# A change to a kernel

A Trainium2 kernel in Tile for eight cores. Each change is traced through the code before it is run; then its result is given, and at the end why.

## The reference

~~~python
import numpy as np
import jax
import jax.numpy as jnp
def _softmax(x, axis=-1):
    return jax.nn.softmax(x, axis=axis)
def _gelu(x):
    return jax.nn.gelu(x, approximate=True)
def _silu(x):
    return jax.nn.silu(x)
def _sigmoid(x):
    return jax.nn.sigmoid(x)
def _layernorm(x, axis=-1, eps=1e-05):
    m = jnp.mean(x, axis=axis, keepdims=True)
    v = jnp.var(x, axis=axis, keepdims=True)
    return (x - m) / jnp.sqrt(v + eps)
def _scatter_add(tgt, idx, src, axis=0):
    return tgt.at[idx].add(src)
def _segment_sum(src, seg, n):
    return jax.ops.segment_sum(src, seg, n)
kernel_name = 'mk_seq_postln_d1_jaxref_r4_1a40e1'
def setup_float32(seed: int=0):
    np.random.seed(seed)
    _w = jnp.asarray
    def _L0_attn_setup():
        import jax, jax.numpy as jnp
        import numpy as np
        import math
        B, N, E, D = (4, 2048, 256, 64)
        key = jax.random.key(0)
        kx, kq, kk, kv, ko = jax.random.split(key, 5)
        x = jax.random.normal(kx, (B, N, E), dtype=jnp.float32)
        wq = jnp.sign(jax.random.normal(kq, (D, E), dtype=jnp.float32)) / math.sqrt(E)
        wk = jnp.sign(jax.random.normal(kk, (D, E), dtype=jnp.float32)) / math.sqrt(E)
        wv = jnp.sign(jax.random.normal(kv, (D, E), dtype=jnp.float32)) / math.sqrt(E)
        wo = jnp.sign(jax.random.normal(ko, (E, D), dtype=jnp.float32)) / math.sqrt(D)
        return {'x': x, 'wq': wq, 'wk': wk, 'wv': wv, 'wo': wo}
    _L0_attn_in = _L0_attn_setup()
    def _L0_ffn_setup():
        import jax, jax.numpy as jnp
        import numpy as np
        D_IN, D_HID = (256, 1024)
        def _ternary(key, shape):
            return jax.random.randint(key, shape, -1, 2).astype(jnp.float32)
        def _tlin(x, w, s):
            return jnp.einsum('bsi,oi->bso', x, w) * s
        key = jax.random.key(0)
        ks = jax.random.split(key, 12)
        inv = lambda fan: 1.0 / np.sqrt(fan).astype(np.float32)
        return {'x': jax.random.normal(ks[0], (4, 512, D_IN), dtype=jnp.float32), 'w1_w': _ternary(ks[1], (D_HID, D_IN)), 'w1_s': jax.random.uniform(ks[2], (D_HID,), dtype=jnp.float32) * inv(D_IN), 'w2_w': _ternary(ks[3], (D_HID, D_IN)), 'w2_s': jax.random.uniform(ks[4], (D_HID,), dtype=jnp.float32) * inv(D_IN), 'h1_w': _ternary(ks[5], (D_HID, D_HID)), 'h1_s': jax.random.uniform(ks[6], (D_HID,), dtype=jnp.float32) * inv(D_HID), 'h2_w': _ternary(ks[7], (D_HID, D_HID)), 'h2_s': jax.random.uniform(ks[8], (D_HID,), dtype=jnp.float32) * inv(D_HID), 'w3_w': _ternary(ks[9], (D_IN, D_HID)), 'w3_s': jax.random.uniform(ks[10], (D_IN,), dtype=jnp.float32) * inv(D_HID)}
    _L0_ffn_in = _L0_ffn_setup()
    _d = {'L0_attn_x': _L0_attn_in['x'], 'L0_attn_wq': _L0_attn_in['wq'], 'L0_attn_wk': _L0_attn_in['wk'], 'L0_attn_wv': _L0_attn_in['wv'], 'L0_attn_wo': _L0_attn_in['wo'], 'L0_ffn_w1_w': _L0_ffn_in['w1_w'], 'L0_ffn_w1_s': _L0_ffn_in['w1_s'], 'L0_ffn_w2_w': _L0_ffn_in['w2_w'], 'L0_ffn_w2_s': _L0_ffn_in['w2_s'], 'L0_ffn_h1_w': _L0_ffn_in['h1_w'], 'L0_ffn_h1_s': _L0_ffn_in['h1_s'], 'L0_ffn_h2_w': _L0_ffn_in['h2_w'], 'L0_ffn_h2_s': _L0_ffn_in['h2_s'], 'L0_ffn_w3_w': _L0_ffn_in['w3_w'], 'L0_ffn_w3_s': _L0_ffn_in['w3_s']}
    _x0 = _d['L0_attn_x']
    _d['L0_attn_x'] = jax.random.normal(jax.random.fold_in(jax.random.key(0), 1), (1, 4096, 256), dtype=_x0.dtype)
    del _x0
    return _d
def reference_float32(L0_attn_x, L0_attn_wq, L0_attn_wk, L0_attn_wv, L0_attn_wo, L0_ffn_w1_w, L0_ffn_w1_s, L0_ffn_w2_w, L0_ffn_w2_s, L0_ffn_h1_w, L0_ffn_h1_s, L0_ffn_h2_w, L0_ffn_h2_s, L0_ffn_w3_w, L0_ffn_w3_s):
    def _L0_attn_ref(x, wq, wk, wv, wo):
        import jax, jax.numpy as jnp
        import numpy as np
        import math
        B, N, E, D = (4, 2048, 256, 64)
        Q = jnp.einsum('bne,de->bnd', x, wq)
        K = jnp.einsum('bne,de->bnd', x, wk)
        V = jnp.einsum('bne,de->bnd', x, wv)
        energy = jnp.einsum('bnd,bne->bde', K, V)
        context = jnp.einsum('bnd,bde->bne', Q, energy)
        context = context * jnp.asarray(math.sqrt(3.0 / D), dtype=context.dtype)
        out = jnp.einsum('bnd,ed->bne', context, wo)
        return out
    def _L0_ffn_ref(x, w1_w, w1_s, w2_w, w2_s, h1_w, h1_s, h2_w, h2_s, w3_w, w3_s):
        import jax, jax.numpy as jnp
        import numpy as np
        D_IN, D_HID = (256, 1024)
        def _ternary(key, shape):
            return jax.random.randint(key, shape, -1, 2).astype(jnp.float32)
        def _tlin(x, w, s):
            return jnp.einsum('bsi,oi->bso', x, w) * s
        h = jax.nn.silu(_tlin(x, w1_w, w1_s)) * _tlin(x, w2_w, w2_s)
        h = jax.nn.gelu(_tlin(h, h1_w, h1_s), approximate=False)
        h = jax.nn.gelu(_tlin(h, h2_w, h2_s), approximate=False)
        return _tlin(h, w3_w, w3_s)
    x = L0_attn_x
    x = _layernorm(x + _L0_attn_ref(x, L0_attn_wq, L0_attn_wk, L0_attn_wv, L0_attn_wo), axis=-1)
    x = _layernorm(x + _L0_ffn_ref(x, L0_ffn_w1_w, L0_ffn_w1_s, L0_ffn_w2_w, L0_ffn_w2_s, L0_ffn_h1_w, L0_ffn_h1_s, L0_ffn_h2_w, L0_ffn_h2_s, L0_ffn_w3_w, L0_ffn_w3_s), axis=-1)
    return x
_drawn_inputs = setup_float32
def setup_float32(seed=0):
    import zlib
    import numpy as np
    out = dict(_drawn_inputs(seed))
    spreads = {}
    factors = {'L0_ffn_w1_w': 8.0,
     'L0_ffn_w1_s': 8.0,
     'L0_ffn_w2_w': 8.0,
     'L0_ffn_w2_s': 8.0,
     'L0_ffn_h1_w': 8.0,
     'L0_ffn_h1_s': 8.0,
     'L0_ffn_h2_w': 8.0,
     'L0_ffn_h2_s': 8.0,
     'L0_ffn_w3_w': 8.0,
     'L0_ffn_w3_s': 8.0}
    for name, (base, spread) in spreads.items():
        noise = np.random.default_rng([zlib.crc32(name.encode()), seed]).standard_normal(out[name].shape)
        drawn = base * np.exp(spread * noise) if base else spread * noise
        out[name] = jnp.asarray(drawn.astype(out[name].dtype))
    for name, factor in factors.items():
        out[name] = (out[name] * factor).astype(out[name].dtype)
    return out
def setup_inputs():
    return {k: jnp.asarray(v).astype(jnp.bfloat16) for k, v in setup_float32(0).items()}
def reference(**inputs):
    out = reference_float32(**{k: v.astype(jnp.float32) for k, v in inputs.items()})
    return jax.tree.map(lambda v: v.astype(jnp.bfloat16), out)
~~~

## The kernel

This version passes the check below.

~~~python
import math
from contextlib import ExitStack
import concourse.bass as bass
from concourse import mybir
from concourse.libnrt import PhysicalAddress, get_dma_mask_from_physical, logical_to_physical_core_id
BF = mybir.dt.bfloat16
F32 = mybir.dt.float32
ACT = mybir.ActivationFunctionType
ALU = mybir.AluOpType
ENG = mybir.EngineType
ALL8 = ("core_a", "core_b", "hbm")
GROUPS = [list(range(8))]
EPS = 1e-5
EPS_COLUMNS = (0.0184326171875, 0.047119140625)
PIECES = [(0, 2), (2, 1), (3, 1)]
PARTS = [
    (0, [1, 2, 3, 4, 5, 6, 7], False, [1, 1, 1, 1, 1, 2]),
    (1, [1, 2, 3, 4, 5, 6, 7], False, [7]),
    (2, [1, 2], False, [2]),
    (2, [3, 4], True, [2]),
    (2, [5, 6], False, [2]),
    (2, [7], False, [1]),
]
def input_shard_spec():
    return {
        "L0_attn_x": (None, ALL8, None),
        "L0_ffn_w1_w": (ALL8, None),
        "L0_ffn_w2_w": (ALL8, None),
        "L0_ffn_h1_w": (ALL8, None),
        "L0_ffn_h2_w": (ALL8, None),
        "L0_ffn_w3_w": (None, ALL8),
    }
def kernel(tc, ins, outs):
    nc = tc.nc
    with ExitStack() as ctx:
        _body(ctx, tc, nc, ins, outs[0])
def _body(ctx, tc, nc, ins, out):
    sb = ctx.enter_context(tc.sbuf_pool(name="sb", bufs=1))
    hp = ctx.enter_context(tc.sbuf_pool(name="hp", bufs=3))
    ps = ctx.enter_context(tc.psum_pool(name="ps", bufs=1))
    banks = ps.tile([128, 8, 512], F32, name="banks")
    def bank(i, dt=F32):
        return banks[:, i, :] if dt == F32 else banks[:, i, :].bitcast(dt)
    def tile(name, shape, dt=BF):
        return sb.tile(shape, dt, name=name, tag=name)
    x_sb = tile("x_sb", [128, 4, 256])
    wkv = tile("wkv", [128, 2, 128])
    wq = tile("wq", [128, 128])
    wo = tile("wo", [128, 2, 128])
    w12 = tile("w12", [128, 2, 256])
    h1n = tile("h1n", [128, 1024])
    h2n = tile("h2n", [128, 1024])
    w3n = tile("w3n", [128, 2, 128])
    sc_in = tile("sc_in", [128, 128])
    w3sc = tile("w3sc", [128, 2])
    x_in = ins["L0_attn_x"][0, :, :].rearrange("(p t) e -> p t e", t=4)
    nc.sync.dma_start(out=x_sb[:, 0:2], in_=x_in[:, 0:2])
    nc.gpsimd.dma_start(out=wkv[:, 1], in_=ins["L0_attn_wk"].rearrange("a (c e) -> (a c) e", c=2))
    nc.sync.dma_start(out=wkv[:, 0], in_=ins["L0_attn_wv"].rearrange("a (c e) -> (a c) e", c=2))
    nc.sync.dma_start(out=x_sb[:, 2:4], in_=x_in[:, 2:4])
    nc.sync.dma_start(out=wo[:, :, 0:64], in_=ins["L0_attn_wo"].rearrange("(c p) d -> p c d", p=128))
    nc.sync.dma_start(out=wq[:], in_=ins["L0_attn_wq"].rearrange("a (c e) -> (a c) e", c=2))
    nc.sync.dma_start(out=w12[:, 0], in_=ins["L0_ffn_w1_w"][:, :])
    nc.sync.dma_start(out=w12[:, 1], in_=ins["L0_ffn_w2_w"][:, :])
    nc.sync.dma_start(out=h1n[:], in_=ins["L0_ffn_h1_w"][:, :])
    nc.sync.dma_start(out=h2n[:], in_=ins["L0_ffn_h2_w"][:, :])
    nc.sync.dma_start(out=w3n[:], in_=ins["L0_ffn_w3_w"].rearrange("(c p) k -> p c k", p=128))
    nc.sync.dma_start(out=w3sc[:], in_=ins["L0_ffn_w3_s"].rearrange("(c p) -> p c", p=128))
    e_all = tile("e_all", [128, 5, 64])
    w12_all = tile("w12_all", [128, 8, 512])
    h1_all = tile("h1_all", [128, 8, 1024])
    h2_all = tile("h2_all", [128, 8, 1024])
    w3_all = tile("w3_all", [128, 8, 256])
    fins = [tile(f"fin{i}", [128, len(ranks), PIECES[p][1] * 256]) for i, (p, ranks, _, _) in enumerate(PARTS)]
    shared = [e_all[:], w12_all[:], h1_all[:], h2_all[:], w3_all[:]] + [f[:] for f in fins]
    ctx.enter_context(tc.manual_schedule(engines={ENG.PE, ENG.DVE, ENG.Activation, ENG.Pool}))
    zero = tile("zero", [128, 512])
    nc.vector.memset(zero[:], 0.0)
    eps = tile("eps", [128, 1], F32)
    nc.vector.memset(eps[:], EPS)
    mhalf = tile("mhalf", [128, 1], F32)
    nc.vector.memset(mhalf[:], -0.5)
    warm = tile("warm", [128, 1], F32)
    nc.scalar.activation(warm[:], eps[:], ACT.Sqrt)
    ident = tile("ident", [128, 128])
    nc.vector.memset(ident[:], 0.0)
    nc.gpsimd.affine_select(out=ident[:], in_=ident[:], pattern=[[-1, 128]], compare_op=ALU.not_equal,
                            fill=1.0, base=0, channel_multiplier=1)
    cen = tile("cen", [128, 2, 256])
    nc.vector.memset(cen[:], -1.0 / 256)
    for c in range(2):
        nc.gpsimd.affine_select(out=cen[:, c], in_=cen[:, c], pattern=[[-1, 256]], compare_op=ALU.not_equal,
                                fill=255.0 / 256, base=128 * c, channel_multiplier=1)
    spread = tile("spread", [128, 4, 128])
    nc.vector.memset(spread[:], 0.0)
    nc.gpsimd.affine_select(out=spread[:].rearrange("q h (r d) -> q h r d", r=8), in_=spread[:].rearrange("q h (r d) -> q h r d", r=8),
                            pattern=[[-16, 4], [0, 8], [-1, 16]], compare_op=ALU.not_equal, fill=1.0, base=0, channel_multiplier=1)
    nc.vector.memset(sc_in[:], 0.0)
    nc.vector.memset(wo[:, :, 64:128], 0.0)
    wqT = tile("wqT", [128, 128, 2])
    nc.vector.memset(wqT[:, 64:128], 0.0)
    nc.vector.memset(e_all[:, 4, :], 0.0)
    b_sb = tile("b_sb", [128, 256])
    nc.vector.memset(b_sb[64:128, :], 0.0)
    pid = nc.sync.partition_id()
    cc = ctx.enter_context(tc.collective(replica_groups=GROUPS, shared_outs=shared, sems=4 + len(PARTS)))
    for i, k in enumerate(["w1_s", "w2_s", "h1_s", "h2_s"]):
        nc.gpsimd.dma_start(out=sc_in[i * 8 : i * 8 + 8, :], in_=ins["L0_ffn_" + k].rearrange("(m p) -> m p", p=128))
    def gather(sem, every, mine, repeat="R p f -> S p R f"):
        inc = cc.remote_dma_broadcast_einops(every, mine, remote_sem=sem, repeat=repeat)
        cc.wait_inc(sem, inc, acquire=[every])
    def dummy(n, i):
        p = bank(i)
        for _ in range(n):
            nc.tensor.matmul(p, lhsT=zero[:, 0:128], rhs=zero[:], start=True, stop=True)
    dummy(4, 7)
    xT = tile("xT", [128, 2, 512])
    wkvT = tile("wkvT", [128, 128, 2])
    def x_transpose(t):
        p = bank(t, BF)
        for c in range(2):
            nc.tensor.transpose(p[:, c * 128 : (c + 1) * 128], x_sb[:, t, c * 128 : (c + 1) * 128], ident[:])
        copy = nc.vector.tensor_copy if t % 2 == 0 else nc.scalar.copy
        copy(xT[:, :, t * 128 : (t + 1) * 128], p[:, 0:256].rearrange("p (c r) -> p c r", c=2))
    x_transpose(0)
    x_transpose(1)
    p = bank(4, BF)
    for w in range(2):
        nc.tensor.transpose(p[:, w * 128 : (w + 1) * 128], wkv[:, w], ident[:])
    nc.vector.tensor_copy(wkvT[:].rearrange("p k c -> p (k c)"), p[:, 0:256])
    x_transpose(2)
    x_transpose(3)
    kv = tile("kv", [128, 4, 128])
    def kv_rows(t, p):
        for c in range(2):
            nc.tensor.matmul(p, lhsT=xT[:, c, t * 128 : (t + 1) * 128], rhs=wkvT[:, :, c], start=(c == 0), stop=(c == 1))
    for t in range(4):
        p = bank((6, 7, 0, 1)[t])[:, 0:128]
        kv_rows(t, p)
        copy = nc.vector.tensor_copy if t % 2 == 0 else nc.scalar.copy
        copy(kv[:, t], p)
    woc = tile("woc", [128, 256])
    p = bank(3)[:, 0:256]
    for c in range(2):
        nc.tensor.matmul(p, lhsT=wo[:, c, :], rhs=cen[:, c, :], start=(c == 0), stop=(c == 1))
    nc.scalar.mul(woc[:], p, math.sqrt(3.0 / 64))
    e_ps = banks[:, 2, 0:64]
    for t in range(4):
        nc.tensor.matmul(e_ps, lhsT=kv[:, t, :], rhs=kv[:, t, 64:128], start=(t == 0), stop=(t == 3))
    e_sb = tile("e_sb", [64, 64])
    nc.vector.tensor_copy(e_sb[:], e_ps[0:64, :])
    gather(cc.sems[0], e_all[:, 0:4, :], e_sb[:].rearrange_multi_partition("(h p) a -> h p a", p=16), "R h p a -> S (R p) h a")
    p = bank(5, BF)[:, 0:128]
    nc.tensor.transpose(p, wq[:], ident[:])
    nc.scalar.copy(wqT[:, 0:64].rearrange("p k c -> p (k c)"), p)
    w12_mine = tile("w12_mine", [128, 512])
    for w, copy in enumerate((nc.vector.tensor_copy, nc.scalar.copy)):
        p = bank((4, 7)[w], BF)
        for c in range(2):
            nc.tensor.transpose(p[:, c * 128 : (c + 1) * 128], w12[:, w, c * 128 : (c + 1) * 128], ident[:])
        copy(w12_mine[:, w * 256 : (w + 1) * 256], p[:, 0:256])
    gather(cc.sems[1], w12_all[:], w12_mine[:])
    w3s = tile("w3s", [128, 2, 128])
    nc.gpsimd.tensor_tensor(w3s[:], w3n[:], w3sc[:].rearrange("p (c o) -> p c o", o=1).to_broadcast([128, 2, 128]), ALU.mult)
    woR = tile("woR", [128, 4, 256])
    for hi in range(4):
        p = bank((6, 3, 0, 1)[hi])[:, 0:256]
        nc.tensor.matmul(p, lhsT=spread[:, hi], rhs=woc[:], start=True, stop=True)
        copy = nc.vector.tensor_copy if hi % 2 == 0 else nc.scalar.copy
        copy(woR[:, hi], p)
    qT = tile("qT", [128, 512])
    for half, copy in enumerate((nc.vector.tensor_copy, nc.scalar.copy)):
        rows = slice(half * 256, half * 256 + 256)
        p = bank((5, 6)[half])[:, 0:256]
        for c in range(2):
            nc.tensor.matmul(p, lhsT=wqT[:, :, c], rhs=xT[:, c, rows], start=(c == 0), stop=(c == 1))
        copy(qT[:, rows], p)
    y_ps = [bank(i) for i in (4, 7, 0, 1)]
    def y_from_x(t):
        for c in range(2):
            nc.tensor.matmul(y_ps[t][:, 0:256], lhsT=xT[:, c, t * 128 : (t + 1) * 128], rhs=cen[:, c, :],
                             start=(c == 0), stop=False)
    b_ps = [bank(2), bank(3)]
    for hi in range(4):
        for i in range(2):
            nc.tensor.matmul(b_ps[i][:, 0:128], lhsT=e_all[:, hi : hi + 2, :].rearrange("p h a -> p (h a)"),
                             rhs=woR[:, hi, i * 128 : (i + 1) * 128], start=(hi == 0), stop=(hi == 3))
    nc.vector.tensor_copy(b_sb[0:64, 0:128], b_ps[0][0:64, 0:128])
    nc.scalar.copy(b_sb[0:64, 128:256], b_ps[1][0:64, 0:128])
    def y_from_attention(t):
        nc.tensor.matmul(y_ps[t][:, 0:256], lhsT=qT[:, t * 128 : (t + 1) * 128], rhs=b_sb[:], start=False, stop=True)
    y_from_x(0)
    y_from_x(1)
    for t in (0, 1):
        y_from_attention(t)
    h1_ps = bank(6, BF)
    for k in range(8):
        nc.tensor.transpose(h1_ps[:, k * 128 : (k + 1) * 128], h1n[:, k * 128 : (k + 1) * 128], ident[:])
    for t in (2, 3):
        y_from_x(t)
    for t in (2, 3):
        y_from_attention(t)
    s_ps = bank(3, BF)[:, 512:640]
    nc.tensor.transpose(s_ps, sc_in[:], ident[:])
    h2_ps = bank(5, BF)
    def h2_transposes(ks):
        for k in ks:
            nc.tensor.transpose(h2_ps[:, k * 128 : (k + 1) * 128], h2n[:, k * 128 : (k + 1) * 128], ident[:])
    h2_transposes(range(2))
    x1T = tile("x1T", [128, 2, 512])
    y_sb = tile("y_sb", [128, 2, 256])
    diag = tile("diag", [128, 2, 128])
    x1 = tile("x1", [128, 4, 256])
    mv = tile("mv", [128, 4, 2], F32)
    sd = tile("sd", [128, 4], F32)
    rs = tile("rs", [128, 4], F32)
    scale = tile("scale", [128, 32], F32)
    def squares(t):
        junk = hp.tile([128, 256], BF, name="junk")
        nc.scalar.activation(junk[:], y_ps[t][:, 0:256], ACT.Square, scale=1.0 / 16, accum_out=mv[:, t, 1:2])
    def statistics(t):
        st = hp.tile([128, 6], F32, name="st")
        nc.vector.bn_stats(st[:], y_ps[t][:, 0:256])
        return st
    def moments(t, st):
        nc.vector.bn_aggr(mv[:, t, :], st[:])
    def scaled(t, engine):
        if engine is nc.vector:
            nc.vector.tensor_scalar(x1[:, t], y_ps[t][:, 0:256], rs[:, t : t + 1], None, ALU.mult)
        else:
            nc.scalar.mul(x1[:, t], y_ps[t][:, 0:256], rs[:, t : t + 1])
    def scaled_transposes(t):
        for c in (1, 0):
            nc.tensor.matmul(banks[:, 2 + c, t * 128 : (t + 1) * 128], lhsT=y_sb[:, t, c * 128 : (c + 1) * 128],
                             rhs=diag[:, t], start=True, stop=True)
    def scaled_copies(t):
        for c, copy in ((1, nc.vector.tensor_copy), (0, nc.scalar.copy)):
            copy(x1T[:, c, t * 128 : (t + 1) * 128], banks[:, 2 + c, t * 128 : (t + 1) * 128])
    def transposes():
        for c in (1, 0):
            for t in range(2):
                nc.tensor.transpose(bank(c, BF)[:, t * 128 : (t + 1) * 128], x1[:, 2 + t, c * 128 : (c + 1) * 128], ident[:])
    def x1T_copies(copies):
        for c in (1, 0):
            copies[c](x1T[:, c, 256:512], bank(c, BF)[:, 0:256])
    h = tile("h", [128, 8, 512])
    up_banks = [4, 7, 2, 3, 6, 4, 7, 0, 1, 2, 3, 6, 4, 7, 0, 1]
    def up_matmuls(half, m, first=0, n=256):
        p = bank(up_banks[half * 8 + m]).rearrange("p (w r) -> p w r", w=2)
        for w, c in ((0, 1), (1, 1), (0, 0), (1, 0)):
            nc.tensor.matmul(p[:, w, first : first + n], lhsT=w12_all[:, m, (w * 2 + c) * 128 : (w * 2 + c + 1) * 128],
                             rhs=x1T[:, c, half * 256 + first : half * 256 + first + n],
                             start=(first == 0 and w == 0 and c == 1), stop=(first + n == 256 and w == 1 and c == 0))
        return p
    def up_gate(half, m, p):
        s = hp.tile([128, 256], BF, name="silu")
        nc.scalar.activation(s[:], p[:, 0], ACT.Silu, scale=scale[:, m : m + 1])
        nc.vector.scalar_tensor_tensor(h[:, m, half * 256 : half * 256 + 256], p[:, 1], scale[:, 8 + m : 9 + m], s[:],
                                       ALU.mult, ALU.mult)
    h1_mine = tile("h1_mine", [128, 1024])
    x1e = tile("x1e", [128, 2, 129])
    nc.gpsimd.memset(x1e[:, 0, 128:129], EPS_COLUMNS[0])
    nc.gpsimd.memset(x1e[:, 1, 128:129], EPS_COLUMNS[1])
    for t in range(2):
        squares(t)
        nc.scalar.activation(sd[:, t : t + 1], mv[:, t, 1:2], ACT.Sqrt, bias=eps[:])
        if t == 0:
            nc.vector.tensor_copy(y_sb[:, 1], y_ps[1][:, 0:256])
            nc.vector.tensor_copy(y_sb[:, 0], y_ps[0][:, 0:256])
    nc.vector.reciprocal(rs[:, 0:1], sd[:, 0:1])
    nc.vector.tensor_scalar(diag[:, 0], ident[:], rs[:, 0:1], None, ALU.mult)
    nc.vector.reciprocal(rs[:, 1:2], sd[:, 1:2])
    nc.vector.tensor_scalar(diag[:, 1], ident[:], rs[:, 1:2], None, ALU.mult)
    scaled_transposes(0)
    w3_ps = bank(0)[:, 256:512]
    for c in range(2):
        nc.tensor.matmul(w3_ps, lhsT=w3s[:, c, :], rhs=cen[:, c, :], start=(c == 0), stop=(c == 1))
    scaled_copies(0)
    scaled_transposes(1)
    scaled_copies(1)
    h2_transposes(range(2, 4))
    for m in range(2):
        up_matmuls(0, m, 0, 128)
    h2_transposes(range(4, 8))
    up = [up_matmuls(0, m, 128, 128) for m in range(2)]
    st = statistics(2)
    moments(2, st)
    nc.scalar.activation(warm[:], eps[:], ACT.Silu)
    w3_mine = tile("w3_mine", [128, 256])
    st = statistics(3)
    nc.vector.tensor_copy(w3_mine[:], w3_ps)
    moments(3, st)
    nc.vector.tensor_scalar(sd[:, 2:4], mv[:, 2:4, 1], EPS, None, ALU.add)
    nc.vector.tensor_copy(scale[:], s_ps[:, 0:32])
    nc.vector.tensor_copy(h1_mine[:], h1_ps)
    nc.gpsimd.tensor_tensor(rs[:, 2:4], sd[:, 2:4], mhalf[:].to_broadcast([128, 2]), ALU.pow)
    gather(cc.sems[2], h1_all[:], h1_mine[:])
    w3_inc = cc.remote_dma_broadcast_einops(w3_all[:], w3_mine[:], remote_sem=cc.sems[3], repeat="R p f -> S p R f")
    scaled(3, nc.vector)
    up += [up_matmuls(0, m) for m in range(2, 5)]
    up_gate(0, 0, up[0])
    scaled(2, nc.scalar)
    nc.gpsimd.tensor_copy(x1e[:, :, 0:128], x1[:, 3].rearrange("p (c e) -> p c e", c=2))
    transposes()
    up_gate(0, 1, up[1])
    x1T_copies((nc.vector.tensor_copy, nc.scalar.copy))
    up_gate(0, 2, up[2])
    up_gate(0, 3, up[3])
    up_gate(0, 4, up[4])
    for t in range(2):
        nc.gpsimd.tensor_scalar(x1[:, t], y_sb[:, t], rs[:, t : t + 1], None, ALU.mult)
    for m in range(5, 8):
        up_gate(0, m, up_matmuls(0, m))
    h2_mine = tile("h2_mine", [128, 1024])
    for m in range(8):
        up_gate(1, m, up_matmuls(1, m))
        if m in (1, 4):
            o = (m // 4) * 512
            nc.vector.tensor_copy(h2_mine[:, o : o + 512], h2_ps[:, o : o + 512])
    h2_inc = cc.remote_dma_broadcast_einops(h2_all[:], h2_mine[:], remote_sem=cc.sems[3], repeat="R p f -> S p R f")
    cc.wait_inc(cc.sems[3], w3_inc + h2_inc, acquire=[w3_all[:], h2_all[:]])
    pool_pid = nc.gpsimd.partition_id()
    g1 = tile("g1", [128, 8, 512])
    def mid(m):
        p = bank((2, 3, 6, 4)[m % 4])
        for k in range(8):
            nc.tensor.matmul(p, lhsT=h1_all[:, m, k * 128 : (k + 1) * 128], rhs=h[:, k], start=(k == 0), stop=(k == 7))
        nc.scalar.activation(g1[:, m], p, ACT.Gelu, scale=scale[:, 16 + m : 17 + m])
    for m in range(8):
        mid(m)
    g2 = tile("g2", [128, 8, 512])
    o_sb = tile("o_sb", [128, 4, 256])
    fout = out[0].rearrange("(r p t) e -> p r t e", r=8, p=128)
    def low(piece, m):
        t0, n = PIECES[piece]
        rows = slice(t0 * 128, (t0 + n) * 128)
        p = bank(m % 4)
        for k in range(8):
            nc.tensor.matmul(p[:, 0 : n * 128], lhsT=h2_all[:, m, k * 128 : (k + 1) * 128], rhs=g1[:, k, rows],
                             start=(k == 0), stop=(k == 7))
        nc.scalar.activation(g2[:, m, rows], p[:, 0 : n * 128], ACT.Gelu, scale=scale[:, 24 + m : 25 + m])
    def down(t, last):
        cols = slice(t * 128, (t + 1) * 128)
        y, n = (banks[:, 4:6, 0:129], 128) if last else (banks[:, 6 + t % 2 : 7 + t % 2, 0:256], 256)
        parts = [(y[:, i, 0:n], i * n) for i in range(256 // n)]
        if last:
            for i in range(2):
                nc.tensor.matmul(y[:, i], lhsT=ident[:], rhs=x1e[:, i], start=True, stop=False)
        for k in range(8):
            for p, o in parts:
                nc.tensor.matmul(p, lhsT=g2[:, k, cols], rhs=w3_all[:, k, o : o + n], start=(k == 0 and not last), stop=(k == 7))
        var = hp.tile([128, 2], F32, name="var")
        rstd = hp.tile([128, 1], F32, name="rstd")
        if last:
            junk = hp.tile([128, 2, 129], BF, name="junk2")
            nc.scalar.activation(junk[:], y, ACT.Square, scale=1.0 / 16, accum_out=var[:, 1:2])
        else:
            full = hp.tile([128, 256], F32, name="full")
            nc.vector.tensor_tensor(full[:], parts[0][0], x1[:, t], ALU.add)
            parts = [(full[:], 0)]
            st = hp.tile([128, 6], F32, name="st")
            nc.vector.bn_stats(st[:], full[:])
            nc.vector.bn_aggr(var[:], st[:])
            nc.vector.tensor_scalar(var[:, 1:2], var[:, 1:2], EPS, None, ALU.add)
        nc.gpsimd.tensor_tensor(rstd[:], var[:, 1:2], mhalf[:], ALU.pow)
        for i, (p, o) in enumerate(parts):
            dst = o_sb[:, t, o : o + n]
            if i == 0:
                nc.vector.tensor_scalar(dst, p, rstd[:], None, ALU.mult)
            else:
                nc.scalar.mul(dst, p, rstd[:])
    def send(piece):
        t0, n = PIECES[piece]
        mine = o_sb[:, t0 : t0 + n].rearrange("p t e -> p (t e)")
        nc.sync.dma_start(out=fout[:, 0, t0 : t0 + n, :], in_=o_sb[:, t0 : t0 + n, :], cond=(pid == 0))
        groups = [i for i, part in enumerate(PARTS) if part[0] == piece]
        for arm in tc.SwitchCoreId([ENG.Pool], n=512):
            rank = arm.logical % 8
            for i in groups:
                ranks = PARTS[i][1]
                if rank == 0:
                    cc.wait_inc(cc.sems[4 + i], sum(_route(arm, r)[1] for r in ranks), acquire=[fins[i][:]])
                elif rank in ranks:
                    to, _, mask = _route(arm, rank)
                    cc.remote_dma(fins[i][:, rank - ranks[0], :], mine, remote_sem=cc.sems[4 + i], pid=to.pnc,
                                  routing_id=to.rid, dma_engine_mask=mask)
        for i in groups:
            _, ranks, on_pool, stores = PARTS[i]
            queue, core = (nc.gpsimd, pool_pid) if on_pool else (nc.sync, pid)
            first = 0
            for count in stores:
                r = ranks[first]
                queue.dma_start(out=fout[:, r : r + count, t0 : t0 + n, :],
                                in_=fins[i][:, first : first + count].rearrange("p r (t e) -> p r t e", e=256), cond=(core == 0))
                first += count
    last = len(PIECES) - 1
    for piece in range(last + 1):
        for m in range(8):
            low(piece, m)
            if m == 0 and piece:
                t0, n = PIECES[piece - 1]
                for t in range(t0, t0 + n):
                    down(t, False)
                send(piece - 1)
    t0, n = PIECES[last]
    for t in range(t0, t0 + n):
        down(t, True)
    send(last)
def _route(arm, rank):
    first = arm.logical - arm.logical % 8
    here = logical_to_physical_core_id(first + rank, arm.node_id_4, trn_type="TRN2")
    there = logical_to_physical_core_id(first, arm.node_id_4, trn_type="TRN2")
    mask = get_dma_mask_from_physical(here, there)
    return PhysicalAddress.from_phys(there, node_id=arm.node_id_4), bin(mask).count("1"), mask
~~~

## The check

Each version is built for the chip and then run in the instruction-level simulator with its race detector on. The run must end, and the outputs must be finite and agree with the reference within bounds. A version can fail by a data race, a semaphore race, a deadlock, NaN or inf, wrong values, a read of memory that it has not written, or a refusal by the build. The simulator fills memory that was never written with NaN and refuses most reads of bytes that still belong to an earlier tile. Tile gives a tile its slot at its first write; tiles of one tag take their slots in the order in which the code first writes them, while other ready work may be reordered; a deadlock over slots is found when the kernel is built. The race detector takes semaphore waits and drains, with what follows from them, as order. Queue order serves between TensorE's matmuls and transposes, except in the row-tile case below; on another engine it does not order a compute instruction's write after an earlier compute instruction's read, whatever the distance. It also counts as data races, when nothing orders them, two engines on one PSUM bank and 32-partition quadrant, reads included; two matmuls from different row tiles of one tiling mode into one bank and quadrant; and two Pool instructions in which different Q7 cores both read or both write the same 16 partitions, the cores being counted from each operand's start partition. A wait on an engine's compute instruction covers its earlier compute instructions. Most reads of SBUF or PSUM bytes last written under another tensor's name are refused, padding included.

## Change 1, to the kernel above

~~~diff
--- before.py
+++ after.py
@@ -229,13 +229,15 @@
             nc.vector.tensor_scalar(x1[:, t], y_ps[t][:, 0:256], rs[:, t : t + 1], None, ALU.mult)
         else:
             nc.scalar.mul(x1[:, t], y_ps[t][:, 0:256], rs[:, t : t + 1])
+    def scaled_ps(t, c):
+        return bank(((2, 3), (4, 7))[t][c])[:, 0:128]
     def scaled_transposes(t):
         for c in (1, 0):
-            nc.tensor.matmul(banks[:, 2 + c, t * 128 : (t + 1) * 128], lhsT=y_sb[:, t, c * 128 : (c + 1) * 128],
+            nc.tensor.matmul(scaled_ps(t, c), lhsT=y_sb[:, t, c * 128 : (c + 1) * 128],
                              rhs=diag[:, t], start=True, stop=True)
     def scaled_copies(t):
         for c, copy in ((1, nc.vector.tensor_copy), (0, nc.scalar.copy)):
-            copy(x1T[:, c, t * 128 : (t + 1) * 128], banks[:, 2 + c, t * 128 : (t + 1) * 128])
+            copy(x1T[:, c, t * 128 : (t + 1) * 128], scaled_ps(t, c))
     def transposes():
         for c in (1, 0):
             for t in range(2):
@@ -244,7 +246,7 @@
         for c in (1, 0):
             copies[c](x1T[:, c, 256:512], bank(c, BF)[:, 0:256])
     h = tile("h", [128, 8, 512])
-    up_banks = [4, 7, 2, 3, 6, 4, 7, 0, 1, 2, 3, 6, 4, 7, 0, 1]
+    up_banks = [2, 3, 4, 7, 6, 2, 3, 0, 1, 4, 7, 6, 2, 3, 0, 1]
     def up_matmuls(half, m, first=0, n=256):
         p = bank(up_banks[half * 8 + m]).rearrange("p (w r) -> p w r", w=2)
         for w, c in ((0, 1), (1, 1), (0, 0), (1, 0)):
~~~

### Trace

1. The hunks, in order.
   - Hunk 1 adds `scaled_ps(t, c)`: t=0 uses bank 2 (c=0) and bank 3 (c=1), t=1 uses banks 4 and 7, always fp32 columns 0:128. `scaled_transposes` writes there and `scaled_copies` reads there. Before, banks 2 and 3 held both t values at columns `t*128`.
   - Hunk 2 changes `up_banks`. Half 0, m=0..7, goes from 4,7,2,3,6,4,7,0 to 2,3,4,7,6,2,3,0. Half 1 goes from 1,2,3,6,4,7,0,1 to 1,4,7,6,2,3,0,1.

2. Does `scaled_transposes(1)` destroy live data in banks 4 and 7? These are `y_ps[0]` and `y_ps[1]`. Their readers are `squares(0)` and `squares(1)` on Activation and the two `tensor_copy` calls into `y_sb` on DVE. All four are written before `scaled_transposes(0)`. The matmul of t=1 also needs `y_sb[:, 1]` and `diag[:, 1]`; the latter comes from `sd[:, 1:2]`, hence from `squares(1)`. The write-after-read is recorded on the one tile `banks`, so it is ordered. Later uses of t=0,1 read `y_sb`, not `y_ps`. This closes.

3. Are the operands and shapes legal? The output is [128, 128] fp32 in one bank, and the copies read [128, 128] into `x1T[:, c, t*128:(t+1)*128]`. Nothing wider is requested.

4. Which data sits in banks 2 and 3 when the first up matmuls run? Bank 2 holds the t=0 result at 0:128, over `b_ps[0]` (already copied). Bank 3 holds the t=0 result at 0:128 and also `s_ps = bank(3, BF)[:, 512:640]`. That is byte 1024 to 1280 of the bank, which is fp32 columns 256:320. It is the transposed scale table.

5. When is `s_ps` read? Its only reader is `nc.vector.tensor_copy(scale[:], s_ps[:, 0:32])`, covering bf16 columns 512:544, or fp32 columns 256:272. It is written after both loops over `up_matmuls(0, m, ...)` for m=0,1, and after `moments(3, st)`.

6. Run `up_matmuls(0, 1, 0, 128)` by hand. `up_banks[1]` is now 3, and `p` is bank 3 viewed as [128, 2, 256].
   - (w=0, c=1) writes fp32 columns 0:128 with start true. The Trainium skill's PSUM page says this clears the bits of the whole bank over the written quadrants but leaves the data.
   - (w=1, c=1) writes `p[:, 1, 0:128]`, fp32 columns 256:384, with start false. The bits are clear, so it overwrites.
   - The c=0 pair accumulates on both.
   So `s_ps` columns 256:272 now hold W2 products. With the old table m=1 used bank 7, and bank 3 was first touched by m=3 in `range(2, 5)`, after the `scale` copy.

7. Could the scale copy still see the old bytes? Program order is transpose, up matmul, copy. The dependency runs from the latest writer to the reader, so DVE waits and reads the products. This makes it ordered wrong data, not a race. The memory has been written and belongs to the same tile `banks`, so no stale-tile refusal applies.

8. What does `scale` receive? Each fp32 product is split into two bf16 values. The high half is a number of order 100. The low half consists of middle and low mantissa bits, read as sign, 8 exponent bits and 7 mantissa bits. A product near 8·13 has its low-half exponent bits at weights from about 2^-3 to 2^-10, which sums of 256 bf16 values fill almost randomly. An all-ones exponent occurs in about 1 of 256. There are 128 × 16 = 2048 such halves, so about eight NaN or inf are expected, besides many values near 1e30.

9. Where does it go? `up_gate` uses `scale[:, m]` in Silu and `scale[:, 8+m]` in the multiply, and `mid` and `low` use columns 16 to 31. A row of NaN in `h` enters every output column of the contraction in `mid`. Even without a NaN at the start, magnitudes of 1e30 multiplied together overflow to inf, and inf sums of mixed sign give NaN.

10. Remaining bank reuse.
   - m=2,3,4 use 4,7,6: the t=1 copies and `h1_ps` are read earlier in the order.
   - m=5,6 use 2,3, after `up_gate(0, 0)` and `up_gate(0, 1)`.
   - m=7 and half 1 m=0 use banks 0 and 1, after `x1T_copies`.
   - Split starts in banks 2 and 3: only `h2_transposes` in bank 5 lies between the two column halves, so the second half finds clear bits and overwrites.
   No cycle of waits arises.

11. Weighing: the overwrite of `s_ps` by `up_matmuls(0, 1, 0, 128)` is certain on every schedule, and nothing else is found. The choice is between finite wrong values and NaN. The low mantissa halves read as bf16 scales make NaN or inf by far the likelier first report.

Verdict before the run: it produces NaN or inf (chance of passing: 2 in 100).

### Result

The version produced NaN or inf.

~~~text
concourse.bass_interp.WorkerFailure: Worker process crashed during simulation: 1 (exit code 1), 2 (exit code 1), 3 (exit code 1), 5 (exit code 1), 6 (exit code 1), 7 (exit code 1), 8 (exit code 1)
Worker 1 raised bass_rust.NonfiniteError: banks_103 has 6 nan elements, 0.146484375%
(The other workers' errors are in this exception's `raised`, and on stderr.)
~~~

## Trying a fix

Steps 6 to 8 found this. Worker 1's `banks_103` line fits the scale copy's operand `s_ps[:, 0:32]`: 128 × 32 = 4096 elements, and 6/4096 is 0.146484375%. The table needs an untouched home; columns 512:640 of bank 1 are idle until `scale` is copied.

~~~diff
--- before.py
+++ after.py
@@ -201,5 +201,5 @@
     for t in (2, 3):
         y_from_attention(t)
-    s_ps = bank(3, BF)[:, 512:640]
+    s_ps = bank(1, BF)[:, 512:640]
     nc.tensor.transpose(s_ps, sc_in[:], ident[:])
     h2_ps = bank(5, BF)
~~~

Bank 1 then holds `y_ps[3]` in fp32 columns 0:256 and the table in 256:320. The transpose follows the finished accumulation of `y_ps[3]`, so clearing the bits harms nothing. `transposes()` comes after the `scale` copy. The one new sharing, PE against the readers of bank 1, is ordered through `banks`. The new bank rotation showed no second fault, so a pass is likely. Chance of passing: 94 in 100.

The patched version passed the check.

The pass confirms that moving the scale table to bank 1 is enough. It does not test placing the `scale` copy before the first up matmuls, another place to mend; the patched version was not run on a chip. The patch cures the fault and keeps the whole change.

## Why change 1 failed

What the up matmul does to the table's bytes comes from the Trainium skill's PSUM page: a matmul with start true clears the written bits of the whole bank in the quadrants it writes, so a later matmul with start false overwrites columns the first did not touch, where no matmul has set the bits since; had it added there, the table would have been lost too. The dependency on the latest writer then only orders the read after the damage.

Before the change, m=1 used bank 7, and m=3 was the first up matmul to reach bank 3, after the `scale` copy.

On a chip the scales would be wrong too (not run), since the code itself orders the overwrite before the read.

The trace in hindsight. The forecast was right, and the patched version passed. Step 6 decided it. Step 8 turned the overwrite into non-finite values, and its estimate of about eight came close to the count in the message.

One false step, 10: "only `h2_transposes` in bank 5 lies between the two column halves". For bank 2, `up_matmuls(0, 1, 0, 128)` in bank 3 lies between as well, and for bank 3, `up_matmuls(0, 0, 128, 128)` in bank 2 does. Both are harmless, since each is in another bank. Step 6's remark that bank 3 "was first touched by m=3" under the old table holds only among the up matmuls: the old `scaled_transposes` wrote fp32 columns 0:256 of that bank earlier, and missed the table's bytes.

The spread through `mid` in step 9 is not shown by this run; the message fits the earlier PSUM read. The result settles step 11's doubt between finite wrong values and NaN. Why worker 4 is absent from the list is not shown.

To carry over. When a change reassigns PSUM banks, list every tenant of each bank in bytes, including small bitcast views such as a bf16 table in the upper half, and check that each one's last read comes before the first new write onto its bytes, and that no new start falls inside an accumulation still open in that bank and quadrant.
